# A change to a kernel

A Trainium2 kernel in raw Bass. Each change is traced through the code before it is run; then its result is given, and at the end why.

## The inputs

From the reference program:

~~~python
kernel_name = 'mk_recurrent_d1_jaxref_r8_d2e35d'
~~~

The reference program's inputs, by name, type and shape:

~~~text
L0_attn_hidden_states: float32 [8, 512, 128]
L0_attn_position_embeddings: float32 [25, 128]
L0_attn_Wq: float32 [128, 128]
L0_attn_Wk: float32 [128, 128]
L0_attn_Wv: float32 [128, 128]
L0_attn_Wpost: float32 [128, 128]
L0_attn_Wrel: float32 [128, 128]
L0_attn_per_dim_scale: float32 [16]
L0_ffn_Wqkv: float32 [6, 128, 3072]
L0_ffn_q_scale: float32 [6, 64]
L0_ffn_k_scale: float32 [6, 64]
L0_ffn_Wo: float32 [6, 1024, 128]
L0_ffn_ln_g: float32 [6, 128]
L0_ffn_ln_b: float32 [6, 128]
L0_ffn_W1: float32 [6, 128, 682]
L0_ffn_b1: float32 [6, 682]
L0_ffn_W2: float32 [6, 341, 128]
L0_ffn_b2: float32 [6, 128]
~~~

## The kernel

This version passes the check below. Parts that the changes do not touch are left out, as marked.

~~~python
import math
from contextlib import ExitStack
import numpy as np
import concourse.bass as bass
from concourse import mybir
ALU = mybir.AluOpType
ACT = mybir.ActivationFunctionType
F32 = mybir.dt.float32
BF16 = mybir.dt.bfloat16
F32R = mybir.dt.float32r
AX_X = mybir.AxisListType.X
P = 128
B, S, D = 8, 512, 128
TB = S // P
# ... lines 15 to 25 left out
DEPTH, HEADS, DH, WIN = 6, 16, 64, 32
INNER = HEADS * DH
HP = HEADS // 2
HALF = DH // 2
# ... lines 30 to 37 left out
def constants():
    c = np.zeros((P, C_END), np.float32)
# ... lines 40 to 47 left out
    c[:, C_PAIR:C_PAIR + P] = p[:, None] // DH == p[None] // DH
# ... lines 49 to 53 left out
def rotary_tables():
    f = np.float32
    half = np.arange(0, DH, 2, dtype=f)
    inv_freq = (f(1.0) / f(10000.0) ** (half / f(DH))).astype(f)
    t = np.arange(S, dtype=f)
    freqs = t[:, None] * inv_freq[None]
    base = (half + f(0.4 * DH)) / f(1.4 * DH)
# ... lines 61 to 63 left out
    sign = np.where(np.arange(P) % DH < HALF, -1.0, 1.0).astype(f)[:, None]
# ... lines 65 to 68 left out
def build(nc, t, out):
    with ExitStack() as top:
        def sb(name, shape, dt=F32, ctx=top):
            return ctx.enter_context(nc.sbuf_tensor(name, shape, dt))
        sems = []
        def sem(name, keep=False):
            s = top.enter_context(nc.semaphore(name))
            if not keep:
                sems.append(s.num)
            return s
        ps = top.enter_context(nc.psum_tensor("ps", [P, 8, 512], F32))
# ... lines 80 to 83 left out
        d_raw = sem("d_raw", keep=True)
        d_in, d_out = sem("d_in"), sem("d_out")
# ... lines 86 to 91 left out
        s_zero, s_stat, s_var, s_rs, s_xn, s_tr, s_xt = (
            sem("s_zero"), sem("s_stat"), sem("s_var"), sem("s_rs"), sem("s_xn"), sem("s_tr"), sem("s_xt"))
        with ExitStack() as ctx:
            xnat = sb("xnat", [P, B, TB, D], ctx=ctx)
            stat = sb("stat", [P, TB, 6], ctx=ctx)
# ... lines 97 to 112 left out
            with nc.Fori(0, B) as b:
                with nc.Block(no_gpsimd_drain=True) as block:
                    @block.vector
                    def _(dve):
                        for k in range(TB):
                            nc.vector.bn_stats(stat[:, k, :], xnat[:, b, k, :]).then_inc(s_stat, 1)
                        dve.wait_ge(s_stat, TB)
                        for k in range(TB):
                            nc.vector.bn_aggr(mv[:, k, :], stat[:, k, :]).then_inc(s_stat, 1)
                        dve.wait_ge(s_stat, 2 * TB)
                        nc.vector.tensor_scalar(lnv[:], mv[:, :, 1], EPS, None, ALU.add).then_inc(s_var, 1)
                        dve.wait_ge(s_rs, 1)
                        for k in range(TB):
                            nc.vector.tensor_scalar(xn[:, k, :], xnat[:, b, k, :], mv[:, k, 0:1],
                                                    rstd[:, k:k + 1], ALU.subtract, ALU.mult).then_inc(s_xn, 1)
                    @block.scalar
                    def _(act):
# ... lines 130 to 132 left out
                        nc.scalar.activation(rstd[:], lnv[:], ACT.Exp, scale=-0.5).then_inc(s_rs, 1)
                        act.wait_ge(s_tr, 1)
                        nc.scalar.copy(xT[:, b, :], ps[:, 0, :]).then_inc(s_xt, 1)
                        act.wait_ge(s_xt, 1)
                        nc.scalar.copy(cx[:, bass.ds(b * SP + CCH, S)], xT[:, b, :])
# ... lines 138 to 144 left out
        with conf:
            chunked_attention(nc, t, conf, sb, sem, clear, con, ident, ps, cx, sT)
        with ExitStack() as ctx:
            transformer(nc, t, ctx, sb, sem, clear, con, ident, ps, xT, d_raw)
        s_z, s_y, s_t4, s_o = sem("s_z"), sem("s_y"), sem("s_t4"), sem("s_o")
        with ExitStack() as ctx:
            d_s = sem("d_s")
# ... lines 152 to 157 left out
            with nc.Fori(0, B) as b:
                with nc.Block(no_gpsimd_drain=True) as block:
                    @block.sync
                    def _(sp):
# ... lines 162 to 164 left out
                        sp.wait_ge(s_o, 1)
# ... lines 166 to 171 left out
                    def _(dve):
                        dve.wait_ge(s_z, 1)
                        dve.wait_ge(d_s, 16)
                        nc.vector.tensor_tensor(y[:], srow[:], z[:], ALU.mult).then_inc(s_y, 1)
                        dve.wait_ge(s_t4, 1)
                        dve.wait_ge(d_in, 16)
                        nc.vector.tensor_tensor(orow[:], ps[:, 0, :].rearrange("p (t d) -> p t d", t=TB),
                                                xrow[:], ALU.add).then_inc(s_o, 1)
# ... lines 180 to 186 left out
def chunked_attention(nc, t, ctx0, sb, sem, clear, con, ident, ps, cx, sT):
    d_st = sem("d_st")
    d_w, s_sp, s_ws, s_wt, s_we, s_re = (
        sem("d_w"), sem("s_sp"), sem("s_ws"), sem("s_wt"), sem("s_we"), sem("s_re"))
    with ExitStack() as ctx:
# ... lines 192 to 204 left out
        with nc.Block(no_gpsimd_drain=True) as block:
# ... lines 206 to 214 left out
            def _(dve):
                dve.wait_ge(d_w, 16 * (6 + CH))
                nc.vector.scalar_tensor_tensor(out=pds[:, 1:2], in0=pds[:, 0:1], scalar=-1.0, in1=pds[:, 0:1],
                                               op0=ALU.mult, op1=ALU.min).then_inc(s_sp, 1)
# ... lines 219 to 224 left out
                nc.vector.tensor_scalar(wqs[:], wnat[:, 0, :], pds[:, 5:6], Q_SCALE,
                                        ALU.mult, ALU.mult).then_inc(s_ws, 1)
# ... lines 227 to 229 left out
                nc.vector.tensor_tensor(relE[:], relT[:].unsqueeze(1).broadcast_to([P, CH, NPOS]),
                                        con[:, C_HM:C_HM + CH].unsqueeze(2).broadcast_to([P, CH, NPOS]),
                                        ALU.mult).then_inc(s_re, 1)
# ... lines 233 to 235 left out
            def _(act):
# ... lines 237 to 241 left out
                nc.scalar.copy(wqkv[:, 0:P], ps[:, 0, 0:P]).then_inc(s_we, 1)
                nc.scalar.mul(wqkv[:, P:2 * P], ps[:, 1, 0:P], K_SCALE).then_inc(s_we, 1)
                nc.scalar.copy(wqkv[:, 2 * P:], ps[:, 2, 0:P]).then_inc(s_we, 1)
                nc.scalar.copy(wpostT[:], ps[:, 3, 0:P]).then_inc(s_we, 1)
                nc.scalar.copy(wrelT[:], ps[:, 4, 0:P]).then_inc(s_we, 1)
                nc.scalar.copy(posT[:], ps[:, 5, 0:NPOS]).then_inc(s_we, 1)
# ... lines 248 to 273 left out
        s_ct, s_pj, s_ev, s_ed, s_mul, s_red, s_sc, s_sm, s_ot, s_oe, s_wp, s_so = (
            sem("s_ct"), sem("s_pj"), sem("s_ev"), sem("s_ed"), sem("s_mul"), sem("s_red"), sem("s_sc"),
            sem("s_sm"), sem("s_ot"), sem("s_oe"), sem("s_wp"), sem("s_so"))
        s_mulp = sem("s_mulp")
        def key_product(eng, c):
            return eng.tensor_tensor(
                prod[:, c % NPR, :].rearrange("p (h k d) -> p h k d", h=CH, k=CTX),
                qb[:, c, :].rearrange("p (h d) -> p h d", h=CH).unsqueeze(2).broadcast_to([P, CH, CTX, CD]),
                kv[:, :, 0, :].rearrange("p k (h d) -> p h k d", h=CH), ALU.mult)
        def value_product(eng, c):
            return eng.tensor_tensor(
                prod[:, c % NPR, :].rearrange("p (h d k) -> p h d k", h=CH, d=CD),
                sc[:, :, c, :].unsqueeze(2).broadcast_to([P, CH, CD, CTX]),
                kv[:, :, 1, :].rearrange("p k (h d) -> p h d k", h=CH), ALU.mult)
        def on_pool(c):
            return c % 2 == 1
        with nc.Fori(0, NTILE) as n:
            with nc.Block(no_gpsimd_drain=True) as block:
                @block.scalar
                def _(act):
                    nc.scalar.copy(ct[:], cx[:, bass.ds(n * TW, CCH + TW)]).then_inc(s_ct, 1)
                    for c in range(CCH):
                        act.wait_ge(s_pj, 3 * c + 1)
                        nc.scalar.copy(qb[:, c, :], ps[:, 3 * c % 6, 0:P])
                        nc.scalar.copy(kv[:, CCH + c, :, :].rearrange("p a d -> p (a d)"),
# ... lines 299 to 304 left out
                    for g in range(3):
                        act.wait_ge(s_ot, g + 1)
                        nc.scalar.copy(obT[:, 4 * g:4 * g + 4, :], ps[:, g, :].rearrange("p (c m) -> p c m", c=4)) \
                           .then_inc(s_oe, 1)
                    for g in range(3):
                        act.wait_ge(s_wp, g + 1)
                        nc.scalar.copy(so[:].rearrange("p m c -> p c m")[:, 4 * g:4 * g + 4, :],
# ... lines 312 to 316 left out
                def _(pe):
# ... lines 318 to 330 left out
                    for g in range(3):
# ... lines 332 to 334 left out
                        last.then_inc(s_ot, 1)
# ... lines 336 to 355 left out
                def _(dve):
                    nc.vector.tensor_copy(pm[:], con[:, bass.ds(n + C_PM, 1)]).then_inc(s_mul, 1)
                    dve.wait_ge(s_mul, 1)
                    for c in range(CCH):
# ... lines 360 to 365 left out
                        nc.vector.tensor_scalar(kv[:, c, :, :].rearrange("p a d -> p (a d)"),
                                                ps[:, k + 2, 0:2 * P], pm[:], None, ALU.mult).then_inc(s_ed, 1)
# ... lines 368 to 374 left out
                        nc.vector.tensor_reduce(dst, prod[:, c % NPR, :].rearrange(view, h=CH, i=dst.shape[2]),
                                                AX_X, ALU.add).then_inc(s_red, 1)
                    for c in range(CCH):
                        if on_pool(c):
                            dve.wait_ge(s_mulp, c // 2 + 1)
                        else:
                            if c >= NPR:
                                dve.wait_ge(s_red, c - NPR + 1)
                            key_product(nc.vector, c).then_inc(s_mul, 1)
                            done += 1
                        sums(c, "p (h i d) -> p h i d", sc[:, :, c, :])
                    dve.wait_ge(s_red, CCH)
                    nc.vector.tensor_tensor(sc[:].rearrange("p h c k -> p h (c k)"),
                                            sc[:].rearrange("p h c k -> p h (c k)"),
                                            rel[:, :, 0:CCH * CTX], ALU.add).then_inc(s_sc, 1)
                    dve.wait_ge(s_sc, 3)
                    rows = sc[:].rearrange("p h c k -> p (h c) k")
                    nc.vector.tensor_reduce(sm[:], rows, AX_X, ALU.add).then_inc(s_sm, 1)
                    dve.wait_ge(s_sm, 1)
                    nc.vector.reciprocal(ri[:], sm[:]).then_inc(s_sm, 1)
                    dve.wait_ge(s_sm, 2)
                    nc.vector.tensor_tensor(rows, rows, ri[:].unsqueeze(2).broadcast_to([P, CH * CCH, CTX]),
                                            ALU.mult).then_inc(s_sc, 1)
                    dve.wait_ge(s_sc, 4)
                    for c in range(CCH):
                        if on_pool(c):
                            dve.wait_ge(s_mulp, CCH // 2 + c // 2 + 1)
                        else:
                            dve.wait_ge(s_red, CCH + c - NPR + 1)
                            value_product(nc.vector, c).then_inc(s_mul, 1)
                            done += 1
                        sums(c, "p (h i k) -> p h i k", ob[:, c, :].rearrange("p (h d) -> p h d", h=CH))
            clear()
def transformer(nc, t, ctx, sb0, sem, clear, con, ident, ps, xT, d_raw):
    def sb(name, shape, dt=F32):
        return sb0(name, shape, dt, ctx=ctx)
    raw = sb("raw", [P, 3 * INNER])
    wh, wl = sb("wh", [P, 3 * INNER], F32R), sb("wl", [P, 3 * INNER], F32R)
    sh, sl = sb("sh", [P, 2 * INNER], F32R), sb("sl", [P, 2 * INNER], F32R)
    wo = sb("wo", [P, HP, D])
    w1h, w1l = sb("w1h", [P, 2 * DI], F32R), sb("w1l", [P, 2 * DI], F32R)
    w2 = sb("w2", [P, NJ, D])
    svec = sb("svec", [P, 4])
    vec = sb("vec", [P, 2 + 2 * NJ + 1])
    V_G, V_B, V_B1, V_B2 = 0, 1, 2, 2 + 2 * NJ
    tab = sb("tab", [P, 4, S])
    maskb = sb("maskb", [P, 256], BF16)
    identb = sb("identb", [P, P], BF16)
    pairr = sb("pairr", [P, P], F32R)
    pairb = sb("pairb", [P, P], BF16)
    xh, xl = sb("xh", [P, S], F32R), sb("xl", [P, S], F32R)
    v = sb("v", [P, 2, TB, INNER])
    sq = sb("sq", [P, 2, S])
    sqlo = sb("sqlo", [P, 2, S], F32R)
    r1 = sb("r1", [P, 2, S])
    ra = sb("ra", [P, 2, S])
    rb = sb("rb", [P, 2, S])
    qn = sb("qn", [P, 2, S])
    kn = sb("kn", [P, 2, WIN + S])
    pr = sb("pr", [P, 2, S])
    stat = sb("stt", [P, 2, 3, 8])
    pt = sb("pt", [P, 2, S])
    on = sb("on", [P, S])
    oT = sb("oT", [P, HP, S])
    fx = sb("fx", [P, S])
    fc = sb("fc", [P, S])
    fq = sb("fq", [P, S])
    fr = sb("fr", [P, S])
    fh, fl = sb("fh", [P, S], F32R), sb("fl", [P, S], F32R)
    gx = sb("gx", [P, NJ, S])
    d_w, d_vs, d_ff = sem("d_lw"), sem("d_vs"), sem("d_ff")
    s_set, s_hi, s_lo = sem("s_set"), sem("t_hi"), sem("t_lo")
# ... lines 447 to 454 stand in the diff
                         "f_fl", "f_w1", "f_gx", "f_gl", "f_h", "f_w2", "f_x2"))
    A, BB, SS, S0, S1, TT, O0, O1 = range(8)
    swapped = raw[:, 0:2 * INNER].rearrange("p (h t d) -> p h t d", t=2, d=HALF)
    def shift_parts(act, dve, slot, hi, lo, s_hi, s_lo):
        if act:
            nc.scalar.copy(hi[0:64, :], xT[0:64, slot, :]).then_inc(s_hi, 1)
            nc.scalar.copy(hi[64:128, 1:], xT[64:128, slot, 0:S - 1]).then_inc(s_hi, 1)
        if dve:
            dve.wait_ge(s_hi, 2)
            nc.vector.tensor_tensor(lo[0:64, :], xT[0:64, slot, :], hi[0:64, :].bitcast(F32),
                                    ALU.subtract).then_inc(s_lo, 1)
            nc.vector.tensor_tensor(lo[64:128, 1:], xT[64:128, slot, 0:S - 1], hi[64:128, 1:].bitcast(F32),
                                    ALU.subtract).then_inc(s_lo, 1)
    clear()
    with nc.Block(no_gpsimd_drain=True) as block:
        @block.sync
        def _(sp):
            sp.dma_start(raw[:], t["L0_ffn_Wqkv"][0]).then_inc(d_raw, 16)
        @block.gpsimd
        def _(pool):
            zeros = (wo, w2, vec, v, qn, kn, pt, oT)
            for z in zeros:
# ... lines 477 to 485 stand in the diff
            nc.vector.memset(xT[:, B, :], 0.0).then_inc(s_hi, 1)
            nc.vector.tensor_copy(maskb[:], con[:, C_MASK:C_MASK + 256]).then_inc(s_hi, 1)
            nc.vector.tensor_copy(identb[:], ident).then_inc(s_hi, 1)
            nc.vector.tensor_copy(pairr[:], con[:, C_PAIR:C_PAIR + P]).then_inc(s_hi, 1)
            nc.vector.tensor_copy(pairb[:], con[:, C_PAIR:C_PAIR + P]).then_inc(s_hi, 1)
            dve.wait_ge(s_hi, 6)
    clear()
    with nc.Block(no_gpsimd_drain=True) as block:
        @block.scalar
        def _(act):
            shift_parts(act, None, 0, xh, xl, s_hi, s_lo)
        @block.vector
        def _(dve):
            shift_parts(None, dve, 0, xh, xl, s_hi, s_lo)
            dve.wait_ge(s_lo, 2)
    clear()
    def attention_weights(l):
        with nc.Block(no_gpsimd_drain=True) as block:
            @block.sync
            def _(sp):
                sp.dma_start(tab[:], t["rotary"]).then_inc(d_w, 16)
                for i, n in ((0, "L0_ffn_q_scale"), (2, "L0_ffn_k_scale")):
                    src = t[n].rearrange("l (d o) -> l d o", o=1)
                    for g in range(4):
                        own, other = (g % 2) * HALF, (1 - g % 2) * HALF
                        sp.dma_start(svec[g * HALF:(g + 1) * HALF, i:i + 1], src[l, own:own + HALF]).then_inc(d_w, 16)
                        sp.dma_start(svec[g * HALF:(g + 1) * HALF, i + 1:i + 2],
                                     src[l, other:other + HALF]).then_inc(d_w, 16)
            @block.scalar
            def _(act):
                act.wait_ge(d_raw, 16)
                nc.scalar.copy(wh[:], raw[:]).then_inc(s_hi, 1)
                for a in range(2):
                    nc.scalar.copy(sh[:].rearrange("p (h t d) -> p h t d", t=2, d=HALF)[:, :, a, :],
                                   swapped[:, :, 1 - a, :]).then_inc(s_hi, 1)
            @block.vector
            def _(dve):
                dve.wait_ge(s_hi, 1)
                nc.vector.tensor_tensor(wl[:], raw[:], wh[:].bitcast(F32), ALU.subtract).then_inc(s_lo, 1)
                dve.wait_ge(s_hi, 3)
                for a in range(2):
                    nc.vector.tensor_tensor(
                        sl[:].rearrange("p (h t d) -> p h t d", t=2, d=HALF)[:, :, a, :], swapped[:, :, 1 - a, :],
                        sh[:].bitcast(F32).rearrange("p (h t d) -> p h t d", t=2, d=HALF)[:, :, a, :],
                        ALU.subtract).then_inc(s_lo, 1)
                dve.wait_ge(d_w, 16 * 17)
                for i in range(4):
                    nc.vector.tensor_scalar(tab[:, i, :], tab[:, i, :], svec[:, i:i + 1], None,
                                            ALU.mult).then_inc(s_lo, 1)
                dve.wait_ge(s_lo, 7)
        nc.sync.sem_clear(d_raw)
        clear()
    def feed_forward_weights(l):
        w1raw = raw[:, 0:2 * DI]
        with nc.Block(no_gpsimd_drain=True) as block:
            @block.sync
            def _(sp):
                sp.dma_start(wo[:], t["L0_ffn_Wo"][l].rearrange("(a p) n -> p a n", p=P)).then_inc(d_w, 16)
                sp.dma_start(w1raw, t["L0_ffn_W1"][l]).then_inc(d_w, 16)
                for j in range(NJ):
                    sp.dma_start(w2[0:JW[j], j, :], t["L0_ffn_W2"][l, j * P:j * P + JW[j], :]).then_inc(d_w, 16)
                sp.wait_ge(d_w, 16 * (2 + NJ))
                sp.wait_ge(s_lo, 1)
                sp.dma_start(raw[:], t["L0_ffn_Wqkv"][(l + 1) % DEPTH]).then_inc(d_raw, 16)
            @block.scalar
            def _(act):
                for i, n in ((V_G, "L0_ffn_ln_g"), (V_B, "L0_ffn_ln_b"), (V_B2, "L0_ffn_b2")):
                    act.dma_start(vec[:, i:i + 1], t[n].rearrange("l (d o) -> l d o", o=1)[l]).then_inc(d_ff, 16)
                b1 = t["L0_ffn_b1"].rearrange("l (d o) -> l d o", o=1)
                for a in range(2):
                    for j in range(NJ):
                        c = V_B1 + a * NJ + j
                        o = a * DI + j * P
                        act.dma_start(vec[0:JW[j], c:c + 1], b1[l, o:o + JW[j]]).then_inc(d_ff, 16)
                act.wait_ge(d_w, 16 * (2 + NJ))
                nc.scalar.copy(w1h[:], w1raw).then_inc(s_hi, 1)
                act.wait_ge(d_ff, 16 * (3 + 2 * NJ))
            @block.vector
            def _(dve):
                dve.wait_ge(s_hi, 1)
                nc.vector.tensor_tensor(w1l[:], w1raw, w1h[:].bitcast(F32), ALU.subtract).then_inc(s_lo, 1)
        clear()
    V_AT = [(0, 0, SS), (0, 1, O0), (1, 0, SS), (2, 0, SS), (3, 0, O1), (4, 0, SS), (4, 0, O1), (5, 1, O0)]
    def round_(pb, nb, drain=False):
        full = not drain
        def live(i, lag):
            return full or i < lag
        def before(i, lag):
            return i if full else min(i, lag)
        def after(eng, s, n):
            if n > 0:
                eng.wait_ge(s, n)
        def v_chunks(i, end):
            return [j for j in range(8) if full and V_AT[j][:2] == (i, end)]
        with nc.Block(no_gpsimd_drain=True) as block:
            @block.tensor
            def _(pe):
                def three(dst, ah, al, bh, bl):
                    nc.tensor.matmul(dst, al, bh, start=True, stop=False)
                    nc.tensor.matmul(dst, ah, bl, start=False, stop=False)
                    return nc.tensor.matmul(dst, ah, bh, start=False, stop=True)
                def project(i, k):
                    after(pe, s_rot, 2 * i + k)
                    c = k * INNER + i * P
                    three(ps[:, A, :], wh[:, c:c + P], wl[:, c:c + P], xh[:], xl[:])
                    three(ps[:, BB, :], sh[:, c:c + P], sl[:, c:c + P], xh[:], xl[:]).then_inc(s_ab, 1)
                def squares(i, k):
                    pe.wait_ge(s_sl, 2 * i + k + 1)
                    after(pe, s_g, 2 * i + k)
                    nc.tensor.matmul(ps[:, SS, :], pairr[:], sqlo[:, k, :], start=True, stop=False)
                    nc.tensor.matmul(ps[:, SS, :], pairb[:], sq[:, k, :].bitcast(BF16)[:, 1::2],
                                     start=False, stop=True).then_inc(s_ssq, 1)
                def values_of(j):
                    hf, tb, bank = j // 4, j % 4, V_AT[j][2]
                    c = 2 * INNER + 512 * hf
                    three(ps[:, bank, :], xh[:, tb * P:(tb + 1) * P], xl[:, tb * P:(tb + 1) * P],
                          wh[:, c:c + 512], wl[:, c:c + 512]).then_inc(s_v, 1)
                def scores(i):
                    after(pe, s_sub, before(i, 1))
                    for e in range(2):
                        nc.tensor.matmul(ps[:, S0 + e, 0:256], identb[:], maskb[:], start=True, stop=False,
                                         skip_group_check=True)
                    pe.wait_ge(s_qkn, 2 * i + 1)
                    for e in range(2):
                        q = qn[e * DH:(e + 1) * DH, (i - 1) % 2, :]
                        k = kn[e * DH:(e + 1) * DH, (i - 1) % 2, :]
                        for wd in range(S // WIN):
                            tb, whi, wlo = wd // 4, wd // 2 % 2, wd % 2
                            strip = (tb % 2 * 2 + wlo) * WIN
                            col = (tb // 2 * 2 + whi) * 2 * WIN
                            last = nc.tensor.matmul(
                                ps[strip:strip + WIN, S0 + e, col:col + 2 * WIN], q[:, wd * WIN:(wd + 1) * WIN],
                                k[:, wd * WIN:(wd + 2) * WIN], start=False, stop=True, skip_group_check=True,
# ... lines 619 to 625 stand in the diff
                                                   pr[:, i % 2, m * P:(m + 1) * P], ident)
                    last.then_inc(s_pt, 1)
                def values(i):
                    after(pe, s_ptev, i)
                    after(pe, s_oev, i)
                    if full and i in (3, 7):
                        pe.wait_ge(s_vev, i + 1)
                        pe.wait_ge(d_vs, 32 if i == 3 else 64)
                    filled = {1: ((s_vev, 2), ()), 3: ((s_x1, 1), (s_vev, 5)), 4: ((s_fe, 1), (s_vev, 7)),
                              5: ((s_gx, 1), (s_gx, 3)), 6: ((s_vev, 8), (s_h, 2)), 7: ((s_h, 3), ())}
                    hp = (i - 3) % HP
                    for whi in range(2):
                        if full and i in filled and filled[i][whi]:
                            pe.wait_ge(*filled[i][whi])
                        for tb in range(TB):
                            for wlo in range(2):
                                for e in range(2):
                                    strip = (tb % 2 * 2 + wlo) * WIN
                                    c = (e * 2 + tb // 2) * P + strip
                                    o = (tb // 2) * P + e * DH
                                    hh = 2 * hp + e
                                    last = nc.tensor.matmul(
                                        ps[strip:strip + WIN, O0 + whi, o:o + DH],
                                        pt[whi * DH:(whi + 1) * DH, (i - 1) % 2, c:c + WIN],
                                        v[whi * DH:(whi + 1) * DH, 1 - wlo, tb, hh * DH:(hh + 1) * DH],
                                        start=True, stop=True, skip_group_check=True,
                                        tile_position=(whi * DH, strip))
                    last.then_inc(s_o, 1)
                def turn_out(i):
                    pe.wait_ge(s_oev, i + 1)
                    pe.wait_ge(s_ptev, before(i + 1, 2))
                    for m in range(4):
                        last = nc.tensor.transpose(ps[:, TT, m * P:(m + 1) * P], on[:, m * P:(m + 1) * P], ident)
                    last.then_inc(s_ot, 1)
                def up(a, j, bank):
                    c = a * DI + j * P
                    three(ps[0:JW[j], bank, :], w1h[:, c:c + JW[j]], w1l[:, c:c + JW[j]], fh[:], fl[:]) \
                        .then_inc(s_w1, 1)
                def middle(i):
                    after(pe, s_oev, before(i, 3))
                    if full:
                        after(pe, s_g, 2 * i)
                    for j in v_chunks(i, 0):
                        values_of(j)
                    if i == 3:
                        pe.wait_ge(s_fx, 2)
                        nc.tensor.matmul(ps[:, SS, :], con[:, C_MEAN:C_MEAN + P], fx[:], start=True,
                                         stop=True).then_inc(s_mean, 1)
                    if i == 5:
                        pe.wait_ge(s_fc, 1)
                        up(1, 1, SS)
                        up(1, 2, O1)
                    if i == 6:
                        pe.wait_ge(s_gx, 3)
                        up(0, 0, SS)
                        up(0, 1, O1)
                    if i == 7:
                        pe.wait_ge(s_h, 3)
                        for j in range(NJ):
                            last = nc.tensor.matmul(ps[:, SS, :], w2[0:JW[j], j, :], gx[0:JW[j], j, :],
                                                    start=(j == 0), stop=(j == NJ - 1))
                        last.then_inc(s_w2, 1)
                def end(i):
                    for j in v_chunks(i, 1):
                        values_of(j)
                    if i == 2:
                        pe.wait_ge(s_otev, 2)
                        for p in range(HP):
                            if p == HP - 1:
                                pe.wait_ge(s_otev, 3)
                            last = nc.tensor.matmul(ps[:, O0, :], wo[:, p, :], oT[:, p, :], start=(p == 0),
                                                    stop=(p == HP - 1))
                        last.then_inc(s_wo, 1)
                    if i == 3:
                        pe.wait_ge(s_fq, 1)
                        nc.tensor.matmul(ps[:, O0, :], con[:, C_MEAN:C_MEAN + P], fq[:], start=True,
                                         stop=True).then_inc(s_var, 1)
                    if i == 4:
                        pe.wait_ge(s_fe, 1)
                        pe.wait_ge(s_fh, 1)
                        pe.wait_ge(s_fl, 1)
                        up(1, 0, O0)
                    if i == 6:
                        pe.wait_ge(s_gx, 1)
                        up(0, 2, O0)
                for i in range(HP):
                    if full:
                        project(i, 0)
                    middle(i)
                    if live(i, 3):
                        values(i)
                    if full:
                        project(i, 1)
                    if live(i, 2):
                        turn_probs(i)
                    if full:
                        pe.wait_ge(*((s_vev, 1), (s_vev, 3), (s_vev, 4), (s_fc, 1), (s_vev, 6), (s_gx, 2), (s_h, 1),
                                     (s_x2, 1))[i])
                        squares(i, 0)
                    if live(i, 1):
                        scores(i)
                    if full:
                        squares(i, 1)
                    if live(i, 3):
                        turn_out(i)
                    end(i)
            @block.scalar
            def _(act):
                nc.scalar.preload_act_table_set(LN_EXP)
                def square(i, k):
                    act.wait_ge(s_ab, 2 * i + k + 1)
                    after(act, s_ssq, 2 * i + k - 1)
                    nc.scalar.activation(sq[:, k, :], ps[:, A, :], ACT.Square).then_inc(s_sq, 1)
                def inverse_norm(i, k):
                    n = 2 * i + 1 if k else 2 * i + 2
                    after(act, s_g, n - 1)
                    nc.scalar.activation(r1[:, k, :], r1[:, k, :], ACT.Ln, scale=RN * RN).then_inc(s_ln, 1)
                    act.wait_ge(s_ln, n)
                    nc.scalar.activation(r1[:, k, :], r1[:, k, :], ACT.Exp, scale=-0.5).then_inc(s_r, 1)
                def values_read(j):
                    act.wait_ge(s_v, j + 1)
                    if j == 4:
                        act.wait_ge(s_o, 3)
                    hf, tb = j // 4, j % 4
                    nc.scalar.copy(v[:, 0, tb, hf * 512:(hf + 1) * 512], ps[:, V_AT[j][2], :]).then_inc(s_vev, 1)
                def gate(j, bank, function=ACT.Gelu):
                    m = JW[j]
                    act.wait_ge(s_w1, j + 1)
                    nc.scalar.activation(gx[0:m, j, :], ps[0:m, bank, :], function,
                                         bias=vec[0:m, V_B1 + NJ + j:V_B1 + NJ + j + 1]).then_inc(s_gx, 1)
                for i in range(HP):
                    if full:
                        square(i, 0)
                    if live(i, 2):
                        after(act, s_sub, i)
                        nc.scalar.activation(pr[:, i % 2, :], pr[:, i % 2, :], ACT.Exp).then_inc(s_exp, 1)
                    for j in v_chunks(i, 0):
                        values_read(j)
                    if i == 5:
                        act.wait_ge(s_gx, 1)
                        nc.scalar.activation(gx[:, 0, :], gx[:, 0, :], ACT.Gelu).then_inc(s_gl, 1)
                        gate(1, SS)
                        gate(2, O1)
                        nc.scalar.preload_act_table_set(LN_EXP)
                    if live(i, 1):
                        inverse_norm(i, 1)
                    if i == 4:
                        act.wait_ge(s_fe, 1)
# ... lines 774 to 784 stand in the diff
                    if full:
                        square(i, 1)
                    if live(i, 2):
                        act.wait_ge(s_pt, i + 1)
                        after(act, s_o, before(i, 3))
                        nc.scalar.copy(pt[:, i % 2, :], ps[:, TT, :]).then_inc(s_ptev, 1)
                    if i == HP - 1 and full:
                        act.wait_ge(s_ab, 2 * HP)
                        shift_parts(act, None, nb, xh, xl, s_xh, None)
                    if i == 4:
                        act.wait_ge(s_fn, 2)
                        nc.scalar.copy(fh[:], fc[:]).then_inc(s_fh, 1)
                    if full:
                        inverse_norm(i, 0)
                    if live(i, 3):
                        act.wait_ge(s_ot, i + 1)
                        nc.scalar.copy(oT_view(oT, (i - 3) % HP),
                                       ps[:, TT, :].rearrange("p (wh t2 t1 s) -> p wh t2 t1 s", wh=2, t2=2, t1=2)) \
                           .then_inc(s_otev, 1)
                    for j in v_chunks(i, 1):
                        values_read(j)
                    if i == 4:
                        gate(0, O0, ACT.Identity)
            @block.gpsimd
            def _(pool):
                def rotate(i, k):
                    n = 2 * i + k
                    pool.wait_ge(s_rot, n + 1)
                    after(pool, s_S, i)
                    dst = kn[:, i % 2, WIN:] if k else qn[:, i % 2, :]
                    nc.gpsimd.tensor_tensor(dst, ra[:, k, :], rb[:, k, :], ALU.add).then_inc(s_add, 1)
                def normalise(i, k):
                    dst = kn[:, (i - 1) % 2, WIN:] if k else qn[:, i % 2, :]
                    after(pool, s_add, 2 * i if k else 2 * i + 1)
# ... lines 819 to 836 stand in the diff
            @block.sync
            def _(sp):
                for hf in range(2 if full else 0):
                    c = slice(512 * hf, 512 * hf + 512)
                    sp.wait_ge(s_vev, 4 * hf + 4)
                    if hf:
                        sp.wait_ge(s_o, 3)
                    sp.dma_start(v[WIN:P, 1, :, c], v[0:P - WIN, 0, :, c]).then_inc(d_vs, 16)
                    sp.dma_start(v[0:WIN, 1, 1:TB, c], v[P - WIN:P, 0, 0:TB - 1, c]).then_inc(d_vs, 16)
                if full:
# ... lines 847 to 861 stand in the diff
                    nc.vector.tensor_scalar(r1[:, k, :], ps[:, SS, :], 1e-24, None, ALU.max).then_inc(s_g, 1)
                def subtract_max(i):
                    b = (i - 1) % 2
                    dve.wait_ge(s_S, i + 1)
                    s4 = ps[:, S0:S1 + 1, 0:256].rearrange("p e (g k) -> p e g k", g=4)
                    after(dve, s_pt, before(i, 2))
                    nc.vector.tensor_reduce(stat[:, b, 0, :].rearrange("p (e g) -> p e g", e=2), s4, AX_X,
                                            ALU.max).then_inc(s_m, 1)
                    dve.wait_ge(s_m, i + 1)
# ... lines 871 to 883 stand in the diff
                    dve.wait_ge(s_gx, NJ)
                    dve.wait_ge(s_w1, NJ + j + 1)
                    nc.vector.scalar_tensor_tensor(out=gx[0:m, j, :], in0=ps[0:m, bank, :],
                                                   scalar=vec[0:m, V_B1 + j:V_B1 + j + 1], in1=gx[0:m, j, :],
# ... lines 888 to 895 stand in the diff
                        dve.wait_ge(s_mean, 1)
                        nc.vector.tensor_tensor(fc[:], fx[:], ps[:, SS, :], ALU.subtract).then_inc(s_fc, 1)
                    if i == 4:
                        dve.wait_ge(s_fr, 2)
                        nc.vector.tensor_tensor(fc[:], fc[:], fr[:], ALU.mult).then_inc(s_fn, 1)
# ... lines 901 to 918 stand in the diff
                    if full:
                        guard(i, 1)
                    if live(i, 1):
                        subtract_max(i)
                    if i == HP - 1 and full:
                        shift_parts(None, dve, nb, xh, xl, s_xh, s_xh)
                    if i == 2:
                        dve.wait_ge(s_wo, 1)
                        nc.vector.tensor_tensor(xT[:, pb, :], ps[:, O0, :], xT[:, pb, :], ALU.add).then_inc(s_x1, 1)
                        dve.wait_ge(s_x1, 1)
                        nc.vector.tensor_copy(fx[0:64, :], xT[0:64, pb, :]).then_inc(s_fx, 1)
                        nc.vector.tensor_copy(fx[64:128, 1:], xT[64:128, pb, 0:S - 1]).then_inc(s_fx, 1)
                    if i == 3:
                        dve.wait_ge(s_var, 1)
                        nc.vector.tensor_scalar(fr[:], ps[:, O0, :], EPS, None, ALU.add).then_inc(s_fe, 1)
                    if i == 6:
                        gated(2, O0)
                if full:
                    dve.wait_ge(s_xh, 4)
                dve.wait_ge(s_x2, 1)
        clear()
    with nc.Fori(0, DEPTH) as l:
        attention_weights(l)
        round_(B - 1 + ((B - l) >> 3), 1)
        feed_forward_weights(l)
        with nc.Fori(1, B) as b:
            round_(b - 1, (b + 1) % B)
    round_(B - 1, None, drain=True)
def oT_view(oT, i):
    return oT[:, i, :].rearrange("p (t2 t1 wh s) -> p wh t2 t1 s", t2=2, t1=2, wh=2)
_INS = ['L0_attn_hidden_states', 'L0_attn_position_embeddings', 'L0_attn_Wq', 'L0_attn_Wk', 'L0_attn_Wv',
        'L0_attn_Wpost', 'L0_attn_Wrel', 'L0_attn_per_dim_scale', 'L0_ffn_Wqkv', 'L0_ffn_q_scale',
        'L0_ffn_k_scale', 'L0_ffn_Wo', 'L0_ffn_ln_g', 'L0_ffn_ln_b', 'L0_ffn_W1', 'L0_ffn_b1', 'L0_ffn_W2',
        'L0_ffn_b2']
def kernel(**inputs):
    import concourse.bacc as bacc
    from concourse.bass_utils import run_bass_kernel_spmd
    nc = bacc.Bacc("TRN2", target_bir_lowering=False, num_devices=1)
    arrays, args = {}, {}
    given = {**inputs, "consts": constants(), "rotary": rotary_tables()}
    for name in _INS + ["consts", "rotary"]:
        a = np.ascontiguousarray(given[name])
        arrays[f"in_{name}"] = a
        args[name] = nc.dram_tensor(f"in_{name}", a.shape, mybir.dt.from_np(a.dtype), kind="ExternalInput").ap()
    out = nc.dram_tensor("out_0", (B, S, D), F32, kind="ExternalOutput").ap()
    build(nc, args, out)
    r = run_bass_kernel_spmd(nc, [arrays], core_ids=[0])
    return r.results[0]["out_0"]
~~~

## The check

Each version is built for the chip and then run in the instruction-level simulator with its race detector on. The run must end, and the outputs must be finite and agree with the reference within bounds. A version can fail by a data race, a semaphore race, a deadlock, NaN or inf, wrong values, a read of memory that it has not written, or a refusal by the build. The simulator fills memory that was never written with NaN and refuses most reads of bytes that still belong to an earlier tile. The race detector takes semaphore waits and drains, with what follows from them, as order. Queue order serves between TensorE's matmuls and transposes, except in the row-tile case below; on another engine it does not order a compute instruction's write after an earlier compute instruction's read, whatever the distance. It also counts as data races, when nothing orders them, two engines on one PSUM bank and 32-partition quadrant, reads included; two matmuls from different row tiles of one tiling mode into one bank and quadrant; and two Pool instructions in which different Q7 cores both read or both write the same 16 partitions, the cores being counted from each operand's start partition. A wait on an engine's compute instruction covers its earlier compute instructions. Most reads of SBUF or PSUM bytes last written under another tensor's name are refused, padding included.

## Change 1, to the kernel above

~~~diff
--- before.py
+++ after.py
@@ -447,8 +447,8 @@
     (s_xh, s_v, s_vev, s_ab, s_sq, s_sl, s_rot, s_g, s_ssq, s_r, s_ln, s_add, s_qkn) = (
         sem(x) for x in ("t_xh", "t_v", "t_vev", "t_ab", "t_sq", "t_sl", "t_rot", "t_g", "t_ssq", "t_r", "t_ln",
                          "t_add", "t_qkn"))
-    (s_S, s_m, s_sub, s_exp, s_rs, s_ri, s_pn, s_pt, s_ptev, s_o, s_oev, s_ot, s_otev) = (
-        sem(x) for x in ("t_S", "t_m", "t_sub", "t_exp", "t_rs", "t_ri", "t_pn", "t_pt", "t_ptev", "t_o", "t_oev",
+    (s_S, s_m, s_sub, s_exp, s_rs, s_ri, s_pt, s_ptev, s_o, s_oev, s_ot, s_otev) = (
+        sem(x) for x in ("t_S", "t_m", "t_sub", "t_exp", "t_rs", "t_ri", "t_pt", "t_ptev", "t_o", "t_oev",
                          "t_ot", "t_otev"))
     (s_wo, s_x1, s_fx, s_mean, s_fc, s_fq, s_var, s_fe, s_fr, s_fn, s_fh, s_fl, s_w1, s_gx, s_gl, s_h, s_w2, s_x2) = (
         sem(x) for x in ("f_wo", "f_x1", "f_fx", "f_mean", "f_fc", "f_fq", "f_var", "f_fe", "f_fr", "f_fn", "f_fh",
@@ -477,9 +477,9 @@
                 nc.gpsimd.memset(z[:], 0.0).then_inc(s_set, 1)
             for z in (w1h, w1l, xh, xl):
                 nc.gpsimd.memset(z[:].bitcast(F32), 0.0).then_inc(s_set, 1)
-            for z in (pr, r1):
+            for z in (pr, r1, stat):
                 nc.gpsimd.memset(z[:], 1.0).then_inc(s_set, 1)
-            pool.wait_ge(s_set, len(zeros) + 6)
+            pool.wait_ge(s_set, len(zeros) + 7)
         @block.vector
         def _(dve):
             nc.vector.memset(fx[:], 0.0).then_inc(s_hi, 1)
@@ -619,7 +619,7 @@
                                 tile_position=(e * DH, strip))
                     last.then_inc(s_S, 1)
                 def turn_probs(i):
-                    pe.wait_ge(s_pn, i + 1)
+                    pe.wait_ge(s_exp, i + 1)
                     after(pe, s_otev, i)
                     for m in range(4):
                         last = nc.tensor.transpose(ps[:, TT, m * P:(m + 1) * P],
@@ -774,11 +774,6 @@
                         nc.scalar.activation(fr[:], fr[:], ACT.Ln).then_inc(s_fr, 1)
                         act.wait_ge(s_fr, 1)
                         nc.scalar.activation(fr[:], fr[:], ACT.Exp, scale=-0.5).then_inc(s_fr, 1)
-                    if live(i, 3):
-                        act.wait_ge(s_o, i + 1)
-                        after(act, s_ot, i)
-                        nc.scalar.copy(on[:].rearrange("p (w c) -> p w c", w=2), ps[:, O0:O1 + 1, 0:256]) \
-                            .then_inc(s_oev, 1)
                     if i == 3:
                         act.wait_ge(s_fc, 1)
                         nc.scalar.activation(fq[:], fc[:], ACT.Square).then_inc(s_fq, 1)
@@ -819,18 +814,12 @@
                     pool.wait_ge(s_r, 2 * i + 1 if k else 2 * i + 2)
                     nc.gpsimd.tensor_tensor(dst, dst, r1[:, k, :], ALU.mult).then_inc(s_qkn, 1)
                 for i in range(HP):
-                    if live(i, 2):
-                        pool.wait_ge(s_ri, i + 1)
-                        p3 = pr[:, i % 2, :].rearrange("p (g k) -> p g k", g=8)
-                        nc.gpsimd.tensor_tensor(p3, p3, stat[:, i % 2, 2, :].unsqueeze(2)
-                                                .broadcast_to([P, 8, 64]), ALU.mult).then_inc(s_pn, 1)
                     if live(i, 1):
                         normalise(i, 1)
                     if full:
                         rotate(i, 0)
                         normalise(i, 0)
                         rotate(i, 1)
-                pool.wait_ge(s_pn, HP if full else 2)
                 pool.wait_ge(s_qkn, 2 * HP if full else 1)
                 if full:
                     pool.wait_ge(s_add, 2 * HP)
@@ -847,15 +836,15 @@
                     sp.wait_ge(d_vs, 64)
             @block.vector
             def _(dve):
-                def lower_squares(i, k):
+                def rotary(i, k):
+                    after(dve, s_add, 2 * i + k - 1)
+                    dve.wait_ge(s_ab, 2 * i + k + 1)
+                    nc.vector.tensor_tensor(rb[:, k, :], ps[:, BB, :], tab[:, 2 * k + 1, :], ALU.mult)
                     dve.wait_ge(s_sq, 2 * i + k + 1)
+                    nc.vector.tensor_tensor(ra[:, k, :], ps[:, A, :], tab[:, 2 * k, :], ALU.mult).then_inc(s_rot, 1)
                     after(dve, s_ssq, 2 * i + k - 1)
                     nc.vector.tensor_tensor(sqlo[:, k, :], sq[:, k, :], sq[:, k, :].bitcast(BF16)[:, 1::2],
                                             ALU.subtract).then_inc(s_sl, 1)
-                def rotary(i, k):
-                    after(dve, s_add, 2 * i + k - 1)
-                    nc.vector.tensor_tensor(rb[:, k, :], ps[:, BB, :], tab[:, 2 * k + 1, :], ALU.mult)
-                    nc.vector.tensor_tensor(ra[:, k, :], ps[:, A, :], tab[:, 2 * k, :], ALU.mult).then_inc(s_rot, 1)
                 def guard(i, k):
                     dve.wait_ge(s_ssq, 2 * i + k + 1)
                     after(dve, s_qkn, 2 * i + k)
@@ -871,13 +860,24 @@
                     nc.vector.tensor_tensor(pr[:, b, :].rearrange("p (e g k) -> p e g k", e=2, g=4), s4,
                                             stat[:, b, 0, :].rearrange("p (e g) -> p e g", e=2).unsqueeze(3)
                                             .broadcast_to([P, 2, 4, 64]), ALU.subtract).then_inc(s_sub, 1)
+                def outputs(i):
+                    dve.wait_ge(s_o, i + 1)
+                    after(dve, s_ri, i)
+                    after(dve, s_ot, i)
+                    nc.vector.tensor_tensor(
+                        on[:].rearrange("p (w g d) -> p w g d", w=2, g=4),
+                        ps[:, O0:O1 + 1, 0:256].rearrange("p w (g d) -> p w g d", g=4),
+                        stat[:, (i - 1) % 2, 2, :].rearrange("p (w g) -> p w g", w=2).unsqueeze(3)
+                        .broadcast_to([P, 2, 4, DH]), ALU.mult).then_inc(s_oev, 1)
                 def row_sums(i):
                     b = i % 2
                     dve.wait_ge(s_exp, i + 1)
                     nc.vector.tensor_reduce(stat[:, b, 1, :], pr[:, b, :].rearrange("p (g k) -> p g k", g=8),
                                             AX_X, ALU.add).then_inc(s_rs, 1)
                     dve.wait_ge(s_rs, i + 1)
-                    nc.vector.reciprocal(stat[:, b, 2, :], stat[:, b, 1, :]).then_inc(s_ri, 1)
+                    nc.vector.reciprocal(
+                        stat[:, b, 2, :].rearrange("p (w t e) -> p e t w", w=2, t=2),
+                        stat[:, b, 1, :].rearrange("p (e t w) -> p e t w", e=2, t=2)).then_inc(s_ri, 1)
                 def gated(j, bank):
                     m = JW[j]
                     dve.wait_ge(s_gl, 1)
@@ -888,8 +888,12 @@
                                                    op0=ALU.add, op1=ALU.mult).then_inc(s_h, 1)
                 for i in range(HP):
                     if full:
-                        lower_squares(i, 0)
                         rotary(i, 0)
+                    if i == 6:
+                        gated(0, SS)
+                        gated(1, O1)
+                    if live(i, 3):
+                        outputs(i)
                     if live(i, 2):
                         row_sums(i)
                     if i == 3:
@@ -901,18 +905,14 @@
                         dve.wait_ge(s_fn, 1)
                         nc.vector.tensor_scalar(fc[:], fc[:], vec[:, V_G:V_G + 1], vec[:, V_B:V_B + 1],
                                                 ALU.mult, ALU.add).then_inc(s_fn, 1)
-                    if i == 6:
-                        gated(0, SS)
-                        gated(1, O1)
                     if i == 7:
                         dve.wait_ge(s_w2, 1)
                         nc.vector.scalar_tensor_tensor(out=xT[:, pb, :], in0=ps[:, SS, :],
                                                        scalar=vec[:, V_B2:V_B2 + 1], in1=xT[:, pb, :],
                                                        op0=ALU.add, op1=ALU.add).then_inc(s_x2, 1)
                     if full:
-                        lower_squares(i, 1)
+                        rotary(i, 1)
                         guard(i, 0)
-                        rotary(i, 1)
                     if i == 4:
                         dve.wait_ge(s_fh, 1)
                         nc.vector.tensor_tensor(fl[:], fc[:], fh[:].bitcast(F32), ALU.subtract).then_inc(s_fl, 1)
~~~

### Trace

1. Hunks in order.
- `s_pn` is dropped from the semaphores.
- Setup: Pool also memsets `stat` to 1.0, and its count goes from +6 to +7.
- `turn_probs` waits on `s_exp` instead of `s_pn`.
- ACT loses the copy of banks O0/O1 (6, 7) into `on`, with its waits on `s_o` and `s_ot`.
- Pool loses the product of `pr` with `stat[..,2,:]`, with its `s_ri` wait and the final `s_pn` wait.
- DVE: `lower_squares` is merged into `rotary`; the new order is rb, ra (`s_rot`), sqlo (`s_sl`).
- DVE gains `outputs(i)`, from banks 6/7 times `stat[:, (i-1)%2, 2, :]` into `on`; the reciprocal writes in the order (w t e).
- The `gated(0/1)` calls move ahead of `outputs`; `rotary(i, 1)` moves ahead of `guard(i, 0)`.

2. Setup count. `zeros` has 8 entries, then 4, then `(pr, r1, stat)` gives 3: 15 increments against `len(zeros) + 7` = 15. `stat` is F32 [P,2,3,8], a plain SBUF memset, and nothing else in that block names it. Closed.

3. Do the reciprocals land on the right outputs? `scores` places a row at `strip = (tb%2*2+wlo)*32`, bank S0+e, column (t*2+whi)*64 with t = tb//2, so `stat[..,1,:]` is (e t w). `values` writes the same strip, bank O0+whi, column t*128 + e*64, so group g = t*2+e in bank w. The reciprocal's output view `"p (w t e) -> p e t w"` has strides e 1, t 2, w 4; its input view has e 4, t 2, w 1. `outputs` reads (w g) with g = (t e). They agree. Partition: the transpose puts query strip+s in column m*128+strip+s, m = e*2+t, which `values` reads as `c`; the output row is strip+s. The scale is per query row, so moving it past the matmul is algebraically exact, and values after exp lie in 0..1.

4. Which head's sums? `exp(i)` and `row_sums(i)` use `pr[i%2]`; `turn_probs(i)` and the copy fill `pt[i%2]`; `values(i)` reads `pt[(i-1)%2]`. So `outputs(i)` needs the reciprocal of trip i-1, slot (i-1)%2. Trip 1: slot 0, `after(dve, s_ri, 1)`. Trip 4: slot 1, `s_ri` 4. Trip 7: slot 0, `s_ri` 7. Trip 0: slot 1, written at trip 7 of the previous round.
Is that last write finished? DVE ends a full round on `dve.wait_ge(s_xh, 4)`, met by its own `shift_parts` instructions issued after reciprocal 7, which covers it. In the very first round, slot 1 holds the memset 1.0, and `pt` and `v` are zeros, giving 0. Slot 0 at trip 1 holds the reciprocal of sums of e. All finite.

5. Does a reciprocal overwrite `stat` under a pending read? The reciprocal of trip i writes the slot read by `outputs(i-1)`, also on DVE, where queue order does not serve. `dve.wait_ge(s_rs, i + 1)` waits on a reduce issued after `outputs(i-1)` and `outputs(i)`, and so covers both. The reduce of trip i overwrites row 1, read by reciprocal i-2; the `s_rs` wait of trip i-1 covered that. Closed.

6. `pr` after the Pool step is gone. PE transpose and DVE reduce both only read it after `s_exp` i+1. The next writer of `pr[i%2]` is `subtract_max(i+1)`, behind `after(dve, s_pt, i+1)` for PE and `s_rs` i+1 for DVE's own read. In the drain round exp 0 takes slot 0 from the previous round and exp 1 takes slot 1 after `s_sub` 1. Closed.

7. `on`. `outputs(i)` waits `after(dve, s_ot, i)`, so `turn_out(i-1)` has read it; PE reads it after `s_oev` i+1. The view covers 2*4*64 = 512 columns, the whole tensor. `values` fills 256 columns in each bank on all four strips. Closed.

8. Banks 6/7: can ACT or PE collide with the DVE read? The read starts at `s_o` i+1. PE writes again in `end(i)` after `turn_out`'s `s_oev` i+1, or in `middle(i+1)` and `values(i+1)` after `s_oev` i+1. ACT readers: chunk 1 in O0 (trip 0 end) is followed by `(s_vev, 2)` before `values(1)`; chunk 4 in O1 by `(s_vev, 5)`; chunk 6 by `(s_vev, 7)`; the gates by `(s_gx, 1)`, `(s_gx, 3)`; chunk 7 by `(s_vev, 8)`. Each lies before the `values` whose `s_o` DVE awaits. Closed.

9. Trip 6: `values(6)` second half waits `(s_h, 2)`. Would `outputs(6)` on DVE block the gating? `gated(0, SS)` and `gated(1, O1)` now come first; they need `s_w1` 4 and 5 from `middle(6)`, which needs `s_gx` 3 (ACT trip 5) and `s_oev` 6 (`outputs(5)`). No cycle. Trip 7: `(s_h, 3)` comes from `gated(2, O0)` at the end of DVE trip 6, and `up(0, 2, O0)` in PE's `end(6)` needs only `s_gx` 1. `s_x2` follows `outputs(7)`, and PE issues `values(7)` before awaiting `s_x2`. Closed.

10. Trips 3 and 4. ACT at 3 waits `s_fc` 1, issued by DVE after `outputs(3)`; `values(3)` needs `s_vev` 5, which ACT's read of chunk 4 gives earlier in trip 3. `values(4)` needs `s_fe` (DVE trip 3) and `s_vev` 7, both ahead. DVE's `s_fr` 2 at trip 4 is met by ACT from `s_fe` alone. No cycle.

11. `rotary`. rb reads BB after `s_ab` 2i+k+1 while ACT squares A: different banks. ra reads A only after `s_sq` 2i+k+1, so ACT has left the bank. PE's next `project` waits `s_rot`, which covers rb, ra and, through DVE's wait, ACT's square. sqlo is overwritten after `s_ssq` 2i+k-1: for i=4, k=1 that is 8, the count of `squares(3,1)`. ACT rewrites `sq[:, k, :]` only after `squares(i,k)`, which waited `s_sl`. Closed.

12. `rotary(i, 1)` before `guard(i, 0)`: it needs `s_add` 2i, given by Pool's `rotate(i-1, 1)`; that needs `s_r` 2i through `normalise(i-1, 0)`, hence `guard(i-1, 0)`, a trip earlier. `s_ab` 2i+2 needs `s_rot` 2i+1 and `values(i)`, neither dependent on `guard(i, 0)`. Closed.

13. Waits lost with ACT's block. The write to `pt[i%2]` still waits `s_o` i, the last reader being `values(i-1)`. `v`'s upper half keeps `act.wait_ge(s_o, 3)`, and `oT` keeps `s_ot` i+1. Pool's lost `s_ri` wait protected `pr` and the read of `stat` in the product that is gone; `rotate` keeps `s_S`, `s_rot`.

14. Drain round: `outputs` runs for i = 0, 1, 2, with slots 1, 0, 1 and `s_ri` waits of 0, 1, 2; `row_sums` gives exactly 2. `middle(3)` waits `s_oev` 3, met. At its end Pool waits only `s_qkn` 1, met by `normalise(0, 1)`.

15. Operands. `outputs` has one PSUM input and one SBUF input, shape [P,2,4,64], the form `subtract_max` also uses. The Trainium skill's PSUM page allows at most one PSUM tensor input on VectorE, which holds. The reciprocal takes [P,2,2,2] views in SBUF on both sides, partition in dim 0.

16. No fault was found. The riskiest new access is reciprocal i overwriting the slot that `outputs(i-1)` read on the same engine; `dve.wait_ge(s_rs, i + 1)` closes it. The body of `clear` is left out, but its call sites are unchanged. The forecast is that the version passes.

Verdict before the run: it passes the check (chance of passing: 88 in 100).

### Result

The version failed with a data race.

~~~text
PsumBankConflict: PSUM bank conflict (core 0): PE WRITE(ps) and the earlier Activation READ(ps) both use PSUM bank 5, partitions 0-31, and nothing orders them: the earlier instruction is Activation instruction #4550 and engine PE is only synchronized with Activation instructions through #4549.
Prior Instruction I-4486 : ACT TensorCopy wait:S[t_ot]>=2 out=[dt.float32@oT_set+3072:[[4096, 128], [64, 2], [128, 4], [1, 64]]] in=[dt.float32@ps_set+2560:[[4096, 128], [1, 512]]]  update:S[t_otev]++1
Current Instruction I-4418 :  PE Matmult wait:S[t_ptev]>=2 out=[dt.float32@ps_set+2560:[[4096, 128], [1, 128]]] in=[dt.float32@con_set:[[651, 128], [1, 128]], dt.float32@on_set:[[512, 128], [1, 128]]] start_tensor_calc=True stop_tensor_calc=True is_transpose=True tile_size=(128, 128) tile_position=(0, 0) 
~~~

## Trying a fix

PE writes bank 5 (`TT`) while ACT may still read it. The ACT read waits `t_ot` 2 and fills `oT` from offset 3072, slot 6 = (1-3)%8, so it is the copy of trip 1. The PE write transposes `on` behind `t_ptev` 2. That is `turn_out(2)` of the drain round, where `before(3, 2)` is 2; a full round would wait for 3. Full rounds run `turn_probs(2)` first, with `s_otev` 2, but the drain round has no `turn_probs(2)`. Before the change `s_oev` 3 came from ACT's copy in trip 2, issued after that read. Change 1 moved this increment to DVE's `outputs`, which does not order ACT's copy of trip 1. A repair can give PE the count `s_otev` i before the transposes. `turn_out` itself is the place, since it holds in both kinds of round. The banks 6 and 7 keep their own waits.

~~~diff
--- before.py
+++ after.py
@@ -655,4 +655,5 @@
                     pe.wait_ge(s_oev, i + 1)
                     pe.wait_ge(s_ptev, before(i + 1, 2))
+                    after(pe, s_otev, i)
                     for m in range(4):
                         last = nc.tensor.transpose(ps[:, TT, m * P:(m + 1) * P], on[:, m * P:(m + 1) * P], ident)
~~~

In the drain round `turn_out(2)` now waits for `s_otev` 2, given by ACT's copy of trip 1, which needs only `turn_out(1)`; no cycle arises. In full rounds `turn_probs(i)` has already awaited the same count, so the wait adds nothing there. No space or increment changes. The remaining risk is another order that ACT's old `s_oev` carried, in the drain round above all; a recount of banks 2, 6 and 7 found none. Chance of passing: 89 in 100.

The patched version passed the check.

The run confirms that the missing order was the one between ACT's `oT` copy and the transposes of `turn_out`, and that no second fault was hidden behind it; the patched version was not run on a chip. The patch cures the fault. In full rounds the added wait asks for a count that `turn_probs` has already awaited, and in the drain round it restores the earlier order, so it gives up no part of the change. The printed code shows no other place to mend.

## Why change 1 failed

The rule that decides the case is the check's: two engines on one PSUM bank and quadrant need order, reads included. The Trainium skill's PSUM page says that such a collision on trn2 raises an error and spoils reads; the overwrite could also corrupt `oT`. A chip is exposed if the two overlap; not run. Before the change, the order came free with a semaphore that ACT itself incremented.

The trace in hindsight. Step 14 left the gap. Its counts of `s_ri`, `s_oev` and `s_qkn` for the drain hold, but it never looked at bank `TT`, and "`middle(3)` waits `s_oev` 3, met" tested only that the count is reached. Step 13 listed waits lost with ACT's block, saying "`oT` keeps `s_ot` i+1". That orders the copy after the transposes it reads, but not the next transposes after the copy. The order that `s_oev` had carried by coming from ACT was never examined.

Step 7 checked `on` alone around `turn_out`, and step 8 checked only banks 6 and 7. Step 16 therefore found no fault, named an access that is ordered as the riskiest, and forecast a pass, which was wrong.

The printed code shows the gap: `outputs` contains no wait on `s_otev`, and `pe.wait_ge(s_otev, 2)` in `end(2)` comes after `turn_out(2)`, too late. The patched version puts a wait for the same count ahead of the transposes.

To carry over. When an instruction that increments a semaphore moves to another engine, list what each waiter gained from the old engine's earlier instructions, and recheck every reused PSUM bank and SBUF buffer, also in drain trips where clamped counts and skipped stages remove other waits.
